# The PE gate matmul over the ring of gathered parts: operand view, dtype and output region

A Trainium2 kernel in Tile, reviewed for correctness before it was run.

## The reference

~~~python
import numpy as np
import jax
import jax.numpy as jnp
def _softmax(x, axis=-1):
    return jax.nn.softmax(x, axis=axis)
def _gelu(x):
    return jax.nn.gelu(x, approximate=True)
def _silu(x):
    return jax.nn.silu(x)
def _sigmoid(x):
    return jax.nn.sigmoid(x)
def _layernorm(x, axis=-1, eps=1e-05):
    m = jnp.mean(x, axis=axis, keepdims=True)
    v = jnp.var(x, axis=axis, keepdims=True)
    return (x - m) / jnp.sqrt(v + eps)
def _scatter_add(tgt, idx, src, axis=0):
    return tgt.at[idx].add(src)
def _segment_sum(src, seg, n):
    return jax.ops.segment_sum(src, seg, n)
kernel_name = 'mk_gnn_preln_d1_gnn_r8_3a1a56'
def setup_inputs(seed: int=0):
    np.random.seed(seed)
    _w = jnp.asarray
    def _rec_inputs():
        import jax
        import jax.numpy as jnp
        _gk = jax.random.key(seed)
        x = -0.0009044 + 1 * jax.random.normal(jax.random.fold_in(_gk, 1), (12500, 32), jnp.float32)
        src = jax.random.randint(jax.random.fold_in(_gk, 2), (400000,), 0, 12500, jnp.int32)
        dst = jax.random.randint(jax.random.fold_in(_gk, 3), (400000,), 0, 12500, jnp.int32)
        _o = jnp.argsort(dst, stable=True)
        src = src[_o]
        dst = dst[_o]
        edge_attr_32 = 0.000196303 + 1.00016 * jax.random.normal(jax.random.fold_in(_gk, 11), (400000, 32), jnp.float32)
        return (x, src, dst, edge_attr_32)
    x, src, dst, edge_attr_32 = _rec_inputs()
    def _L0_gnn_setup():
        import jax, jax.numpy as jnp
        import numpy as np
        N_NODES = 6250
        N_EDGES = 100000
        X_DIM = 32
        E_DIM = 32
        HID = 64
        OUT = 32
        key = jax.random.key(seed)
        ks = jax.random.split(key, 6)
        x = jax.random.normal(ks[0], (N_NODES, X_DIM), dtype=jnp.float32)
        edge_index = jax.random.randint(ks[1], (2, N_EDGES), 0, N_NODES, dtype=jnp.int64)
        edge_attr = jax.random.normal(ks[2], (N_EDGES, E_DIM), dtype=jnp.float32)
        in_dim = 2 * X_DIM + E_DIM
        W1 = jax.random.normal(ks[3], (in_dim, HID), dtype=jnp.float32) * (1.0 / np.sqrt(in_dim))
        b1 = jnp.zeros((HID,), dtype=jnp.float32)
        W2 = jax.random.normal(ks[4], (HID, OUT), dtype=jnp.float32) * (1.0 / np.sqrt(HID))
        b2 = jnp.zeros((OUT,), dtype=jnp.float32)
        return {'x': x, 'edge_index': edge_index, 'edge_attr': edge_attr, 'W1': W1, 'b1': b1, 'W2': W2, 'b2': b2}
    _L0_gnn_all = _L0_gnn_setup()
    _L0_gnn_in = {k: v for k, v in _L0_gnn_all.items() if k in ('W1', 'b1', 'W2', 'b2')}
    del _L0_gnn_all
    return {'x': x, 'src': src, 'dst': dst, 'edge_attr_32': edge_attr_32, 'L0_gnn_W1': _L0_gnn_in['W1'], 'L0_gnn_b1': _L0_gnn_in['b1'], 'L0_gnn_W2': _L0_gnn_in['W2'], 'L0_gnn_b2': _L0_gnn_in['b2']}
def reference(x, src, dst, edge_attr_32, L0_gnn_W1, L0_gnn_b1, L0_gnn_W2, L0_gnn_b2):
    import jax
    import jax.numpy as jnp
    def _L0_gnn_ref(x, edge_index, edge_attr, W1, b1, W2, b2):
        import jax, jax.numpy as jnp
        import numpy as np
        N_NODES = 6250
        N_EDGES = 100000
        X_DIM = 32
        E_DIM = 32
        HID = 64
        OUT = 32
        num_nodes = x.shape[0]
        rol, col = (edge_index[0], edge_index[1])
        e_feat = jnp.concatenate([x[rol], x[col], edge_attr], axis=-1)
        h = jax.nn.relu(e_feat @ W1 + b1)
        v = h @ W2 + b2
        x_cand = jax.ops.segment_max(v, col, num_segments=num_nodes)
        return jnp.maximum(x_cand, x[:, -v.shape[-1]:])
    edge_index = jnp.stack([src, dst])
    h = jnp.maximum(_layernorm(x, axis=-1), 0.0)
    x = x + _L0_gnn_ref(h, edge_index, edge_attr_32, L0_gnn_W1, L0_gnn_b1, L0_gnn_W2, L0_gnn_b2)
    return x
_drawn_inputs = setup_inputs
def setup_inputs(seed=0):
    import zlib
    import numpy as np
    out = dict(_drawn_inputs(seed))
    spreads = {'L0_gnn_b1': (0.0, 0.1), 'L0_gnn_b2': (0.0, 0.1)}
    factors = {}
    for name, (base, spread) in spreads.items():
        noise = np.random.default_rng([zlib.crc32(name.encode()), seed]).standard_normal(out[name].shape)
        drawn = base * np.exp(spread * noise) if base else spread * noise
        out[name] = jnp.asarray(drawn.astype(out[name].dtype))
    for name, factor in factors.items():
        out[name] = (out[name] * factor).astype(out[name].dtype)
    return out
~~~

## The kernel before

This version passed the check below.

~~~python
from contextlib import ExitStack
import concourse.bass as bass
import concourse.tile as tile
from concourse import mybir
from concourse.masks import make_identity
from concourse._compat import with_exitstack
F32 = mybir.dt.float32
F32R = mybir.dt.float32r
F16 = mybir.dt.float16
BF16 = mybir.dt.bfloat16
I32 = mybir.dt.int32
AF = mybir.ActivationFunctionType
ALU = mybir.AluOpType
AX = mybir.AxisListType
DRAM = bass.MemoryType.DRAM
PSUM = bass.MemoryType.PSUM
SP = mybir.EngineType.SP
PE = mybir.EngineType.PE
DVE = mybir.EngineType.DVE
ACT = mybir.EngineType.Activation
POOL = mybir.EngineType.Pool
P = 128
N = 12500
E = 400000
D = 32
HID = 64
NT = 98
NP = P * NT
NS = 4
W = 32
C = 512
J = C // P
K = C // D
NCH = 196
S = NCH * C
SE = E // NS
TS = S // P
EP = NS * S
KEYS = 4
LOAD = 4
A1 = 7
A0 = NT // A1
MM = 4
MMC = range(NCH - 1)
SOME = 3
AHEAD = 4
BLOCK = 14
NB = NCH // BLOCK
FIRST = 16
PIECE = 2 * A0
GP = 3
RING = 24
GATES = (0, 3, 6)
ROUND = 12582912.0
LOW = 1e30
BY_ACT = range(A1 - 2, A1)
ZERO = 392
WEIGHTS = 6 * HID + D + P + 1
EPS = 1e-5
def ap(t, offset, dims):
    return bass.AP(tensor=t.tensor, offset=t.offset + offset, ap=dims)
@with_exitstack
def gnn_kernel(ctx, tc, x, src, src_mm, src_t, dst, dst_ext, lo, lo_c, ends_b, edge_attr, weights, w1, w2, b2, out):
    nc = tc.nc
    const = ctx.enter_context(tc.tile_pool(name="const", bufs=1))
    dram = ctx.enter_context(tc.tile_pool(name="dram", bufs=1, space=DRAM))
    gathered = ctx.enter_context(tc.tile_pool(name="gathered", bufs=RING))
    h_d = dram.tile([NP, D], F32, name="h_d")
    q_d = dram.tile([NP, HID], F32, name="q_d")
    pen_d = dram.tile([EP], BF16, name="pen_d")
    top_d = [dram.tile([NP, D], F32, name=f"top_d{k}") for k in range(2)]
    key_d = dram.tile([len(MMC) * MM * P], F16, name="key_d")
    acc_d = dram.tile([NP, D], F32, name="acc_d")
    v_d = dram.tile([P, D], F32, name="v_d")
    xs = const.tile([P, NT, D], F32, name="xs")
    x_v = x.rearrange("(p t) f -> p t f", p=P)
    h_v = h_d.rearrange("(p t) f -> p t f", p=P)
    pieces = [slice(k, min(k + PIECE, NT)) for k in range(0, NT, PIECE)]
    nc.scalar.dma_start(xs[:, pieces[GP]], x_v[:, pieces[GP]])
    for k in range(GP):
        (nc.sync, nc.scalar)[k % 2].dma_start(xs[:, pieces[k]], x_v[:, pieces[k]])
    src_i = const.tile([P, NCH, K], I32, name="src_i")
    nc.sync.dma_start(src_i.rearrange("p c t -> p (c t)"), src)
    lo_i = const.tile([1, NCH, NS], I32, name="lo_i")
    nc.sync.dma_start(lo_i, lo_c.rearrange("(o c) s -> o c s", o=1))
    ident = const.tile([P, P], F32, name="ident")
    make_identity(nc, ident)
    counts = const.tile([P, W + A1 + A0], F32, name="counts")
    nc.gpsimd.iota(counts[:, :W], pattern=[[1, W]], base=1, channel_multiplier=0,
                   allow_small_or_imprecise_dtypes=True)
    nc.gpsimd.iota(counts[:, W:W + A1], pattern=[[1, A1]], base=0, channel_multiplier=A1,
                   allow_small_or_imprecise_dtypes=True)
    nc.gpsimd.iota(counts[:, W + A1:], pattern=[[1, A0]], base=0, channel_multiplier=0,
                   allow_small_or_imprecise_dtypes=True)
    below = const.tile([P, NCH], F32, name="below")
    for s in range(NS):
        nc.gpsimd.iota(below[s * W:(s + 1) * W], pattern=[[0, NCH]], base=0, channel_multiplier=-1,
                       allow_small_or_imprecise_dtypes=True)
    key_n = const.tile([P, A1], F32, name="key_n")
    nc.gpsimd.iota(key_n, pattern=[[-1, A1]], base=0, channel_multiplier=-A1,
                   allow_small_or_imprecise_dtypes=True)
    hs = const.tile([P, 2, A1, D, A0], F32R, name="hs")
    place_k = const.tile([P, len(MMC) * MM], F32, name="place_k")
    wt = const.tile([P, WEIGHTS], F32, name="wt")
    nc.scalar.dma_start(wt, weights)
    wq = wt[:, 0:4 * HID]
    w1a = wt[:, 4 * HID:5 * HID]
    w1c = wt[:, 5 * HID:6 * HID]
    w2x = wt[:, 6 * HID:6 * HID + D]
    b2r = wt[:, 6 * HID + D:6 * HID + D + P]
    b1c = wt[:, 6 * HID + D + P:WEIGHTS]
    ones = const.tile([P, 1], F32, name="ones")
    nc.gpsimd.memset(ones, 1.0)
    bad = const.tile([P, NB + 1, 2], F32, name="bad")
    nc.gpsimd.memset(bad[:, NB], 0.0)
    general_i = const.tile([1, 1], I32, name="general_i")
    all_parts = []
    gh = {}
    def gather(c, first=0, stop=None):
        n = min(K - MM * (c in MMC), (SE - c * C) // D)
        parts = gh.setdefault(c, [])
        for k in list(range(0, n, SOME))[first:stop]:
            parts.append(gathered.tile([P, SOME, D], F32, name="gh"))
            all_parts.append(parts[-1])
            for i in range(min(SOME, n - k)):
                nc.gpsimd.indirect_dma_start(
                    out=parts[-1][:, i, :], out_offset=None, in_=h_d[:, :],
                    in_offset=bass.IndirectOffsetOnAxis(ap=src_i[:, c, k + i:k + i + 1], axis=0))
    def gather_pair(a, first, stop):
        for x in range(2):
            if a + x < NCH:
                gather(a + x, max(first - J * x, 0), max(stop - J * x, 0) if x == 0 or stop < 2 * J else None)
    def gate(po):
        if len(all_parts) >= RING:
            old = all_parts[len(all_parts) - RING][:, 0, 0:1]
            nc.tensor.matmul(po[0:1, 0:1], old, old, start=True, stop=True)
    early = ctx.enter_context(tc.tile_pool(name="early", bufs=2))
    early_ps = ctx.enter_context(tc.tile_pool(name="early_ps", bufs=1, space=PSUM))
    ctx.enter_context(tc.manual_schedule(engines={SP, PE, DVE, ACT, POOL}))
    consts = early_ps.tile([P, C], F32, name="consts")[:, :W + A1 + A0]
    count_ps, key_ps, place_ps = consts[:, :W], consts[:, W:W + A1], consts[:, W + A1:]
    nc.vector.tensor_copy(consts, counts)
    keys = {}
    hots = {}
    masks = {}
    mm_rows = {}
    hts = {}
    loaded_b, ats = {}, {}
    def group(out, of, last=None):
        nc.vector.tensor_scalar(out, of, 1.0 / A0, 0.5 / A0 - 0.5, op0=ALU.mult, op1=ALU.add)
        nc.vector.tensor_scalar(out, out, ROUND, None, op0=ALU.add)
        nc.vector.tensor_scalar(out if last is None else last, out, ROUND, None, op0=ALU.subtract)
    def places(start, stop):
        se = src_i[:, MMC.start + start:MMC.start + stop, K - MM:]
        pk = place_k.rearrange("p (c m) -> p c m", m=MM)[:, start:stop]
        group(pk, se)
        nc.vector.scalar_tensor_tensor(pk, pk, -float(A0), se, op0=ALU.mult, op1=ALU.add)
    def load_keys(c, queue=nc.scalar):
        if c in MMC and c % KEYS == 0:
            n = min(KEYS, MMC.stop - c)
            kb = early.tile([P, KEYS, MM * P], F16, name="kb", bufs=2)
            queue.dma_start(kb[:, :n], ap(key_d, (c - MMC.start) * MM * P,
                                           [[0, P], [MM * P, n], [1, MM * P]]))
            for k in range(n):
                keys[c + k] = kb[:, k]
    def hot_of(c):
        if c not in hots:
            hots[c] = early.tile([P, A1, MM * P], F32R, name="hot", bufs=2)
        return hots[c]
    def one_hots(c, start, stop):
        if c not in MMC:
            return
        n = stop - start
        nc.vector.tensor_tensor(hot_of(c)[:, start:stop], keys[c][:, None, :].to_broadcast([P, n, MM * P]),
                                key_ps[:, start:stop, None].to_broadcast([P, n, MM * P]), op=ALU.is_equal)
    def one_hots_act(c, groups=BY_ACT):
        if c not in MMC:
            return
        for k in groups:
            away = early.tile([P, MM * P], F32, name="away", bufs=2)
            nc.scalar.activation(away, keys[c], AF.Square, bias=key_n[:, k:k + 1])
            nc.scalar.activation(hot_of(c)[:, k], away, AF.Relu, bias=ones, scale=-1.0)
    def mask_of(c):
        if c in MMC:
            masks[c] = early.tile([P, MM, A0], F32, name="mask", bufs=2)
            nc.vector.tensor_tensor(
                masks[c], place_ps[:, None, :].to_broadcast([P, MM, A0]),
                place_k[:, (c - MMC.start) * MM:(c - MMC.start + 1) * MM, None].to_broadcast([P, MM, A0]),
                op=ALU.is_equal)
    def tile(c, m, held=False):
        if c not in MMC:
            return
        if m == 0:
            mm_rows[c] = early.tile([P, MM, D], F32, name="gm", bufs=6)
        hot = hots[c]
        e = slice(m * P, (m + 1) * P)
        po = early_ps.tile([P, C], F32, name="pv", bufs=3)[:, :D * A0]
        if held:
            gate(po)
        for k in range(A1):
            for part in range(2):
                nc.tensor.matmul(po, hot[:, k, e], hs[:, part, k].rearrange("p f a -> p (f a)"),
                                 start=(k == 0 and part == 0), stop=(k == A1 - 1 and part == 1))
        of_group = po.rearrange("p (f a) -> p f a", a=A0)
        one = early.tile([P, D, A0], F32, name="one", bufs=2)
        nc.vector.tensor_tensor(one, of_group, masks[c][:, m, None, :].to_broadcast([P, D, A0]), op=ALU.mult)
        nc.vector.tensor_reduce(mm_rows[c][:, m, :], one, axis=AX.X, op=ALU.max)
    def to_features(c, part):
        if c >= NCH:
            return
        if c not in hts:
            hts[c] = early.tile([P, K, D], F32, name="ht", bufs=4)
        ht = hts[c]
        n = min(K - MM * (c in MMC), (SE - c * C) // D)
        if part < J:
            r = slice(part * SOME, min((part + 1) * SOME, n))
            if r.start < n:
                nc.vector.transpose(ht[:, r].rearrange("p k e -> p (k e)"),
                                    gh[c][part][:, :r.stop - r.start].rearrange("p k f -> p (k f)"))
        elif c in MMC:
            nc.vector.transpose(ht[:, n:].rearrange("p k e -> p (k e)"),
                                mm_rows.pop(c).rearrange("p k f -> p (k f)"))
        elif n < K:
            nc.vector.memset(ht[:, n:], 0.0)
    def load_block(b, queue=nc.scalar):
        edges = early.tile([P, 2, NS * BLOCK, J], I32, name="di")
        queue.dma_start(edges, dst[:, b])
        ends = early.tile([P, 2, NS * BLOCK], I32, name="ends")
        queue.dma_start(ends, ap(ends_b, b * 2 * NS * BLOCK, [[0, P], [NS * BLOCK, 2], [1, NS * BLOCK]]))
        loaded_b[b] = edges[:, 0], edges[:, 1], ends[:, 0], ends[:, 1]
    def make_block(b):
        di, dn, lo_b, hi_b = loaded_b.pop(b)
        at = ats[b] = early.tile([P, NS * BLOCK, J], F32, name="at")
        step = early.tile([P, NS * BLOCK, J], F32, name="step", bufs=1)
        wide = early.tile([P, NS * BLOCK], F32, name="wide", bufs=1)
        nc.vector.tensor_tensor(at, di, lo_b[:, :, None].to_broadcast([P, NS * BLOCK, J]), op=ALU.subtract)
        nc.vector.tensor_tensor(step, di, dn, op=ALU.is_gt)
        nc.vector.tensor_reduce(bad[:, b, 0:1], step, axis=AX.XY, op=ALU.max)
        nc.vector.tensor_tensor(step, di, dn, op=ALU.not_equal)
        nc.vector.scalar_tensor_tensor(at, at, 1.0, step, op0=ALU.add, op1=ALU.mult)
        nc.vector.tensor_tensor(wide, hi_b, lo_b, op=ALU.subtract)
        nc.vector.tensor_reduce(bad[:, b, 1:2], wide, axis=AX.X, op=ALU.max)
    again = src_i.rearrange("p c t -> p (c t)").bitcast(F32).rearrange("p (t f) -> p t f", f=D)
    with tc.tile_pool(name="nodes", bufs=1) as pool, tc.tile_pool(name="nodes_ps", bufs=2, space=PSUM) as ps:
        sp = pool.tile([P, len(MMC) * MM], I32, name="sp")
        nc.scalar.dma_start(sp, src_mm)
        load_block(0, nc.sync)
        zero = early.tile([P, ZERO], F32, name="zero", bufs=1)
        nc.gpsimd.memset(zero, 0.0)
        h = pool.tile([P, NT, D], F32, name="h")
        sq = pool.tile([P, NT, D], F32, name="sq")
        eps = pool.tile([P, 1], F32, name="eps")
        nc.gpsimd.memset(eps, EPS)
        half = pool.tile([P, pieces[GP].stop - pieces[GP].start, D // 2], F32, name="half")
        lo_w = pool.tile([P, NCH], I32, name="lo_w")
        nc.scalar.dma_start(lo_w, ap(lo, 0, [[NCH, NS], [0, W], [1, NCH]]))
        shares = [(nc.gpsimd if k == GP else nc.vector, pool.tile([P, 2, PIECE], F32, name=f"st{k}"), r)
                  for k, r in enumerate(pieces)]
        def total(v, out, of):
            if v is nc.vector:
                v.tensor_reduce(out, of, axis=AX.X, op=ALU.add)
                return
            k = D // 2
            v.tensor_tensor(half, of[:, :, :k], of[:, :, k:], op=ALU.add)
            while k > 2:
                k //= 2
                v.tensor_tensor(half[:, :, :k], half[:, :, :k], half[:, :, k:2 * k], op=ALU.add)
            v.tensor_tensor(out[:, :, None], half[:, :, 0:1], half[:, :, 1:2], op=ALU.add)
        for k in (0, 1, GP, 2):
            v, st, r = shares[k]
            n = r.stop - r.start
            total(v, st[:, 0, :n], xs[:, r])
            mean = st[:, 0, :n, None].to_broadcast([P, n, D])
            if v is nc.vector:
                v.scalar_tensor_tensor(h[:, r], mean, -1.0 / D, xs[:, r], op0=ALU.mult, op1=ALU.add)
            else:
                v.tensor_scalar(st[:, 0, :n], st[:, 0, :n], 1.0 / D, None, op0=ALU.mult)
                v.tensor_tensor(h[:, r], xs[:, r], mean, op=ALU.subtract)
            nc.scalar.activation(sq[:, r], h[:, r], AF.Square)
        for v, st, r in shares:
            n = r.stop - r.start
            total(v, st[:, 1, :n], sq[:, r])
            nc.scalar.activation(st[:, 0, :n], st[:, 1, :n], AF.Sqrt, scale=1.0 / D, bias=eps)
        for v, st, r in shares:
            n = r.stop - r.start
            nc.vector.reciprocal(st[:, 1, :n], st[:, 0, :n])
            factor = st[:, 1, :n, None].to_broadcast([P, n, D])
            nc.vector.scalar_tensor_tensor(h[:, r], h[:, r], 0.0, factor, op0=ALU.max, op1=ALU.mult)
            nc.sync.dma_start(h_v[:, r], h[:, r])
        for c in range(2):
            gather(c)
        q_v = q_d.rearrange("(p t) o -> p t o", p=P)
        steps = [[(k, min(4, NT - k)) for k in range(t, min(t + 16, NT), 4)] for t in range(0, NT, 16)]
        hts_q = []
        def q_transpose(i):
            fours = steps[i]
            rows = fours[0][1] * D
            hp = ps.tile([P, 4, P], F32, name="hp")
            for j, (k, n) in enumerate(fours):
                nc.tensor.transpose(hp[:n * D, j], h[:, k:k + n].rearrange("p t f -> p (t f)"), ident)
            hts_q.append(pool.tile([P, 4, P], F32, name="hq", bufs=2))
            nc.vector.tensor_copy(hts_q[i][:rows, :len(fours)], hp[:rows, :len(fours)])
        def q_multiply(i):
            fours = steps[i]
            qs = pool.tile([P, 16, HID], F32, name="qs", bufs=4)
            for j in range(0, len(fours), 2):
                two = fours[j:j + 2]
                pp = ps.tile([P, 8, HID], F32, name="pp", bufs=2)
                for m, (k, n) in enumerate(two):
                    nc.tensor.matmul(pp[:, 4 * m:4 * m + n].rearrange("p t o -> p (t o)"), hts_q[i][:n * D, j + m],
                                     wq[:n * D, :n * HID], start=True, stop=True)
                k, n = two[0][0] - fours[0][0], sum(n for _, n in two)
                nc.scalar.activation(qs[:, k:k + n], pp[:, :n], AF.Copy)
            k, n = fours[0][0], sum(n for _, n in fours)
            nc.sync.dma_start(q_v[:, k:k + n], qs[:, :n])
        def parts_of(k):
            r = pieces[k]
            g = slice(r.start // A0, r.stop // A0)
            return [h[:, r].rearrange("p (g a) f -> p g a f", a=A0)] + \
                [hs[:, part, g].rearrange("p g f a -> p g a f") for part in range(2)]
        def split_1(k):
            hr, h1, _ = parts_of(k)
            nc.scalar.activation(h1, hr, AF.Copy)
        def split_2(k):
            hr, h1, h2 = parts_of(k)
            nc.vector.tensor_tensor(h2, hr, h1, op=ALU.subtract)
        for k in range(2):
            split_1(k)
            q_transpose(k)
        key = pool.tile([P, len(MMC) * MM], F32, name="key")
        key16 = pool.tile([P, len(MMC) * MM], F16, name="key16")
        group(key, sp, key16)
        nc.sync.dma_start(key_d.rearrange("(p e) -> p e", p=P), key16)
        load_keys(0, nc.sync)
        de = pool.tile([P, EP // P + 1], I32, name="de")
        nc.sync.dma_start(de, ap(dst_ext, 0, [[EP // P, P], [1, EP // P + 1]]))
        for i in range(len(steps)):
            q_multiply(i)
            if i + 2 < len(steps):
                q_transpose(i + 2)
            if i < len(pieces):
                split_2(i)
                if i + 2 < len(pieces):
                    split_1(i + 2)
        one_hots(0, 0, BY_ACT.start)
        one_hots_act(0)
        places(0, FIRST)
        mask_of(0)
        nc.vector.tensor_tensor(below, below, lo_w, op=ALU.subtract)
        pen = pool.tile([P, EP // P], BF16, name="pen")
        for k in range(0, EP // P, EP // P // 4):
            r = slice(k, k + EP // P // 4)
            nc.vector.tensor_tensor(pen[:, r], de[:, k + 1:k + 1 + EP // P // 4], de[:, r], op=ALU.not_equal)
            nc.scalar.activation(pen[:, r], pen[:, r], AF.Copy, scale=-LOW)
        nc.sync.dma_start(pen_d.rearrange("(p e) -> p e", p=P), pen)
        tile(0, 0)
        to_features(0, 0)
        one_hots_act(1, range(3, A1))
        one_hots(1, 0, 3)
        mask_of(1)
        for m in range(1, MM):
            tile(0, m)
            to_features(0, m)
        to_features(0, J)
    ea_v = edge_attr.rearrange("s f e -> (s f) e")
    with tc.tile_pool(name="edges", bufs=3) as pool, tc.tile_pool(name="edges_ps", bufs=1, space=PSUM) as ps:
        loaded = {}
        windows = {}
        ofs = {}
        bases = {}
        def load(c, queue=nc.scalar):
            if c % LOAD == 0:
                n = min(LOAD, NCH - c) * C
                ea = pool.tile([P, LOAD * C], F32, name="ea", bufs=2)
                nc.sync.dma_start(ea[:, :n], ea_v[:, c * C:c * C + n])
                db = pool.tile([P, LOAD * C], I32, name="db", bufs=2)
                pb = pool.tile([P, LOAD * C], BF16, name="pb", bufs=2)
                queue.dma_start(db[:, :n], ap(dst_ext, 1 + c * C, [[S, NS], [0, D], [1, n]]))
                queue.dma_start(pb[:, :n], ap(pen_d, c * C, [[S, NS], [0, D], [1, n]]))
                for k in range(c, min(c + LOAD, NCH)):
                    loaded[k] = [t[:, (k - c) * C:(k - c + 1) * C] for t in (ea, db, pb)]
            if c % 2 == 0:
                _, base = nc.values_load_multi_w_load_instructions(
                    lo_i[0:1, c:c + 2], engines=[SP], min_val=0, max_val=N,
                    skip_runtime_bounds_check_because="dst is a node, or N where the host pads")
                for k in range(2):
                    bases[c + k] = base[k * NS:(k + 1) * NS]
            qw = pool.tile([P, HID], F32, name="qw", bufs=8)
            for s in range(NS):
                nc.sync.dma_start(qw[s * W:(s + 1) * W, :], q_d[bass.ds(bases[c][s], W), :])
            windows[c] = qw, bases.pop(c)
        def window_hots(c):
            of = ofs[c] = pool.tile([P, C], F32, name="of", bufs=3)
            nc.scalar.activation(of, loaded[c][1], AF.Square, bias=below[:, c:c + 1])
            nc.scalar.activation(of, of, AF.Relu, bias=ones, scale=-1.0)
        def lasts(c):
            last = pool.tile([P, J, NS, W], F32, name="last", bufs=2)
            at = ats[c // BLOCK].rearrange("p (s c) j -> p s c j", s=NS)[:, :, c % BLOCK].rearrange("p s j -> p j s")
            nc.vector.tensor_tensor(last, count_ps[:, None, None, :].to_broadcast([P, J, NS, W]),
                                    at[:, :, :, None].to_broadcast([P, J, NS, W]), op=ALU.is_equal)
            return last
        def leave_1(c, sm):
            px = early_ps.tile([P, C], F32, name="pv", bufs=3).rearrange("p (j q) -> p j q", j=J)
            for j in range(J):
                nc.tensor.transpose(px[:, j, :], sm[:, j * P:(j + 1) * P], ident)
            so = pool.tile([P, J, P], F32, name="so", bufs=2)
            nc.vector.tensor_tensor(so, px, b2r[:, None, :].to_broadcast([P, J, P]), op=ALU.add)
            return so
        def leave_2(c, so, last):
            pw = early_ps.tile([P, C], F32, name="pv", bufs=3)[:, :2 * D]
            for j in range(J):
                for g in range(2):
                    nc.tensor.matmul(pw[g * 2 * W:(g + 1) * 2 * W],
                                     last[:, j, 2 * g:2 * g + 2].rearrange("p s w -> p (s w)"),
                                     so[:, j, g * 2 * D:(g + 1) * 2 * D], start=(j == 0), stop=(j == J - 1))
            wo = pool.tile([P, 2 * D], F32, name="wo")
            nc.scalar.activation(wo, pw, AF.Copy)
            _, base = windows.pop(c)
            for s in range(NS):
                g = slice(s * W, (s + 1) * W)
                nc.sync.dma_start(top_d[s % 2][bass.ds(base[s], W), :], wo[g, s % 2 * D:(s % 2 + 1) * D])
        def into_ph(ph, pairs, start, stop):
            for s in range(NS):
                g = slice(s * D, (s + 1) * D)
                for x, (w, e) in enumerate(pairs):
                    nc.tensor.matmul(ph[s][x * HID:(x + 1) * HID], w[g], e[g], start=start, stop=stop)
        def edges_into(c):
            if c < NCH:
                ph = [ps.tile([P, C], F32, name=f"ph{s}") for s in range(NS)]
                into_ph(ph, [(w1c, loaded[c + x][0]) for x in range(2)], True, False)
                return ph
        def windows_into(c, ph):
            if c < NCH:
                into_ph(ph, [(windows[c + x][0], ofs.pop(c + x)) for x in range(2)], False, False)
        for c in range(AHEAD):
            load(c, nc.sync)
        make_block(0)
        for c in range(2):
            window_hots(c)
        one_hots_act(2)
        for m in range(MM):
            tile(1, m)
            to_features(1, m)
            if m < 2:
                one_hots(2, *((0, 2), (2, BY_ACT.start))[m])
        to_features(1, J)
        for t in top_d:
            nc.scalar.dma_start(ap(t, 0, [[NT * D, P], [ZERO, NT * D // ZERO], [1, ZERO]]),
                                zero[:, None, :].to_broadcast([P, NT * D // ZERO, ZERO]))
        mask_of(2)
        ph = edges_into(0)
        windows_into(0, ph)
        sm = None
        leave = lambda: None
        for c in range(0, NCH, 2):
            a, b = c + 2, c + 3
            gather_pair(a, GATES[0], GATES[1])
            load_keys(a + 2)
            for k in range(c + AHEAD, min(c + AHEAD + 2, NCH)):
                load(k)
            b_next = (c + 3 * AHEAD) // BLOCK
            if c % LOAD and b_next < NB and b_next not in ats and b_next not in loaded_b:
                load_block(b_next)
            tile(a, 0)
            to_features(a, 0)
            ht = [hts.pop(c + x).rearrange("p k e -> p (k e)") for x in range(2)]
            into_ph(ph, [(w1a, ht[x]) for x in range(2)], False, True)
            hid = []
            for s in range(NS):
                hid.append(pool.tile([P, C], F32, name="hid", bufs=6))
                nc.scalar.activation(hid[s], ph[s], AF.Relu, bias=b1c)
            for k in range(a, min(a + 2, NCH)):
                window_hots(k)
            one_hots_act(b)
            one_hots(b, 0, 2)
            tile(a, 1)
            to_features(a, 1)
            one_hots(b, 2, BY_ACT.start)
            mask_of(b)
            tile(a, 2, held=True)
            gather_pair(a, GATES[1], GATES[2])
            to_features(a, 2)
            last = [lasts(c)]
            ph = edges_into(a)
            pv = [early_ps.tile([P, C], F32, name="pv", bufs=3) for x in range(2)]
            for s in range(NS):
                for x in range(2):
                    g = slice(x * HID, (x + 1) * HID)
                    nc.tensor.matmul(pv[x][s * D:(s + 1) * D], w2x[g], hid[s][g], start=True, stop=True)
            windows_into(a, ph)
            leave()
            sms = []
            for x in range(2):
                before = -LOW if sm is None else sm[:, C - 1:C]
                sm = pool.tile([P, C], F32, name="sm", bufs=3)
                nc.vector.tensor_tensor_scan(sm, loaded.pop(c + x)[2], pv[x], before, op0=ALU.add, op1=ALU.max)
                sms.append(sm)
            tile(a, 3)
            one_hots_act(a + 2)
            to_features(a, 3)
            to_features(a, J)
            so = leave_1(c, sms[0])
            last.append(lasts(c + 1))
            tile(b, 0, held=True)
            gather_pair(a, GATES[2], 2 * J)
            if a == NCH - 2:
                nc.gpsimd.tensor_tensor(again.rearrange("p (g a) f -> p g a f", a=A0),
                                        hs[:, 0].rearrange("p g f a -> p g a f"),
                                        hs[:, 1].rearrange("p g f a -> p g a f"), op=ALU.add)
            to_features(b, 0)
            one_hots(a + 2, 0, 2)
            leave_2(c, so, last[0])
            tile(b, 1)
            to_features(b, 1)
            so = leave_1(c + 1, sms[1])
            one_hots(a + 2, 2, BY_ACT.start)
            mask_of(a + 2)
            tile(b, 2)
            to_features(b, 2)
            if c == 2 * AHEAD:
                places(FIRST, len(MMC))
            if (c + 4) % BLOCK == 0 and (c + 4) // BLOCK < NB:
                make_block((c + 4) // BLOCK)
            tile(b, 3, held=True)
            to_features(b, 3)
            to_features(b, J)
            if c == (NB - 1) * BLOCK:
                nc.vector.tensor_scalar(bad[:, :NB, 1], bad[:, :NB, 1], float(W), None, op0=ALU.is_ge)
                nc.vector.tensor_tensor(bad[0:1, NB], lo_i[:, NCH - 1, :2], lo_i[:, 0, 2:], op=ALU.subtract)
                nc.vector.tensor_scalar(bad[0:1, NB], bad[0:1, NB], float(-W), None, op0=ALU.is_gt)
                worst = pool.tile([P, 1], F32, name="worst", bufs=1)
                nc.vector.tensor_reduce(worst, bad, axis=AX.XY, op=ALU.max)
                bp = early_ps.tile([P, C], F32, name="pv", bufs=3)[0:1, 0:1]
                nc.tensor.matmul(bp, worst, ones, start=True, stop=True)
                nc.vector.tensor_copy(general_i, bp)
            leave = lambda c=c + 1, so=so, last=last[1]: leave_2(c, so, last)
        leave()
    with tc.tile_pool(name="out", bufs=1) as pool:
        acc = pool.tile([P, NT, D], F32, name="acc")
        part = pool.tile([P, NT, D], F32, name="part")
        top_v = [t.rearrange("(p t) f -> p t f", p=P) for t in top_d]
        flag = nc.values_load(general_i[0:1, 0:1], min_val=0, max_val=P)
        with tc.If(flag > 0):
            with tc.tile_pool(name="general", bufs=1) as gp, tc.tile_pool(name="general_ps", bufs=1, space=PSUM) as ps:
                acc_v = acc_d.rearrange("(p t) f -> p (t f)", p=P)
                nc.vector.memset(acc, 0.0)
                nc.sync.dma_start(acc_v, acc.rearrange("p t f -> p (t f)"))
                lower = gp.tile([P, P], F32, name="lower")
                nc.gpsimd.iota(lower, pattern=[[-1, P]], base=0, channel_multiplier=1,
                               allow_small_or_imprecise_dtypes=True)
                nc.vector.tensor_scalar(lower, lower, 0.0, None, op0=ALU.is_gt)
                w1f = gp.tile([3 * D, HID], F32, name="w1f")
                nc.sync.dma_start(w1f, w1)
                w2f = gp.tile([HID + 1, D], F32, name="w2f")
                nc.sync.dma_start(w2f[:HID], w2)
                nc.sync.dma_start(w2f[HID:], b2[None, :])
                hid = gp.tile([HID + 1, P], F32, name="hid1")
                nc.vector.memset(hid[HID:], 1.0)
                dst_t = dst_ext[1:1 + EP].rearrange("(s t p) -> s t p", s=NS, p=P)
                ea_t = edge_attr.rearrange("s f (t p) -> s t f p", p=P)
                with tc.For_i(0, TS, 1) as i:
                    for s in range(NS):
                        d_ap = dst_t[s, bass.ds(i, 1), :]
                        dc = gp.tile([P, 1], I32, name="dc")
                        dr = gp.tile([P, P], I32, name="dr")
                        sc = gp.tile([P, 1], I32, name="sc")
                        nc.sync.dma_start(dc, d_ap.rearrange("o p -> p o"))
                        nc.sync.dma_start(dr, d_ap.to_broadcast([P, P]))
                        nc.sync.dma_start(sc, src_t[s, bass.ds(i, 1), :].rearrange("o p -> p o"))
                        xg = gp.tile([P, 2 * D], F32, name="xg")
                        for k, idx in ((0, sc), (1, dc)):
                            nc.gpsimd.indirect_dma_start(
                                out=xg[:, k * D:(k + 1) * D], out_offset=None, in_=h_d[:, :],
                                in_offset=bass.IndirectOffsetOnAxis(ap=idx[:, :1], axis=0))
                        xt = gp.tile([3 * D, P], F32, name="xt")
                        nc.sync.dma_start(xt[2 * D:], ea_t[s, bass.ds(i, 1)].rearrange("o f p -> (o f) p"))
                        pg = ps.tile([2 * D, P], F32, name="pg")
                        nc.tensor.transpose(pg, xg, ident)
                        nc.vector.tensor_copy(xt[:2 * D], pg)
                        p1 = ps.tile([HID, P], F32, name="p1")
                        nc.tensor.matmul(p1, w1f, xt, start=True, stop=True)
                        nc.scalar.activation(hid[:HID], p1, AF.Relu, bias=b1c[:HID])
                        p2 = ps.tile([P, D], F32, name="p2")
                        nc.tensor.matmul(p2, hid, w2f, start=True, stop=True)
                        ve = gp.tile([P, D], F32, name="ve")
                        nc.vector.tensor_copy(ve, p2)
                        nc.sync.dma_start(v_d, ve)
                        sb = gp.tile([P, P, D], F32, name="sb")
                        nc.sync.dma_start(sb, v_d[None, :, :].to_broadcast([P, P, D]))
                        dcf = gp.tile([P, 1], F32, name="dcf")
                        nc.vector.tensor_copy(dcf, dc)
                        eq = gp.tile([P, P], F32, name="eq")
                        nc.vector.tensor_scalar(eq, dr, dcf, None, op0=ALU.is_equal)
                        nc.vector.tensor_tensor(sb, sb, eq[:, :, None].to_broadcast([P, P, D]), op=ALU.mult)
                        top = gp.tile([P, D], F32, name="top")
                        nc.vector.tensor_reduce(top, sb.rearrange("p j f -> p f j"), axis=AX.X, op=ALU.max)
                        nc.vector.tensor_tensor(eq, eq, lower, op=ALU.mult)
                        rep = gp.tile([P, 1], F32, name="rep")
                        nc.vector.tensor_reduce(rep, eq, axis=AX.X, op=ALU.max)
                        nc.vector.scalar_tensor_tensor(rep, rep, float(NP), dcf, op0=ALU.mult, op1=ALU.add)
                        to = gp.tile([P, 1], I32, name="to")
                        nc.vector.tensor_copy(to, rep)
                        old = gp.tile([P, D], F32, name="old")
                        nc.gpsimd.indirect_dma_start(
                            out=old, out_offset=None, in_=acc_d[:, :],
                            in_offset=bass.IndirectOffsetOnAxis(ap=dc[:, :1], axis=0))
                        nc.vector.tensor_tensor(top, top, old, op=ALU.max)
                        nc.gpsimd.indirect_dma_start(
                            out=acc_d[:, :], out_offset=bass.IndirectOffsetOnAxis(ap=to[:, :1], axis=0),
                            in_=top, in_offset=None, bounds_check=NP - 1, oob_is_err=False)
                nc.sync.dma_start(acc.rearrange("p t f -> p (t f)"), acc_v)
                nc.vector.memset(part, 0.0)
                for t, of in zip(top_v, (acc, part)):
                    nc.sync.dma_start(t, of)
        for r in pieces:
            nc.sync.dma_start(acc[:, r], top_v[0][:, r])
            nc.scalar.dma_start(part[:, r], top_v[1][:, r])
        out_v = out.rearrange("(p t) f -> p t f", p=P)
        for r in pieces:
            nc.vector.tensor_tensor(acc[:, r], acc[:, r], part[:, r], op=ALU.max)
            nc.vector.tensor_tensor(acc[:, r], acc[:, r], again[:, r], op=ALU.max)
            nc.vector.tensor_tensor(acc[:, r], acc[:, r], xs[:, r], op=ALU.add)
            nc.sync.dma_start(out_v[:, r], acc[:, r])
def kernel(x, src, dst, edge_attr_32, L0_gnn_W1, L0_gnn_b1, L0_gnn_W2, L0_gnn_b2):
    import numpy as np
    import concourse.bacc as bacc
    from concourse.bass_utils import run_bass_kernel_spmd
    x, src, dst, ea = (np.asarray(a) for a in (x, src, dst, edge_attr_32))
    xp = np.zeros((NP, D), x.dtype)
    xp[:N] = x
    def stripes(a, fill):
        out = np.full((NS, S) + a.shape[1:], fill, a.dtype)
        out[:, :SE] = a.reshape((NS, SE) + a.shape[1:])
        return out
    sp = stripes(src, 0)
    dp = stripes(dst, N)
    dn = np.full((NS, S), N, dst.dtype)
    dn[:, :SE - 1] = dp[:, 1:SE]
    dn[:, SE - 1] = NP
    ep = stripes(ea, 0)
    sc = np.ascontiguousarray(sp.reshape(NS, NCH, K, D).transpose(1, 2, 0, 3).reshape(NCH, K, P))
    sm = sc[MMC.start:MMC.stop, K - MM:]
    w1, w2 = np.asarray(L0_gnn_W1), np.asarray(L0_gnn_W2)
    wt = np.zeros((P, WEIGHTS), w1.dtype)
    for a in range(4):
        g = slice(a * D, (a + 1) * D)
        wt[g, a * HID:(a + 1) * HID] = w1[D:2 * D]
        wt[g, 4 * HID:5 * HID] = w1[:D]
        wt[g, 5 * HID:6 * HID] = w1[2 * D:]
        wt[:, 6 * HID + (1 + a) * D:6 * HID + (2 + a) * D] = np.asarray(L0_gnn_b2)
    for a in range(2):
        g = slice(a * HID, (a + 1) * HID)
        wt[g, 6 * HID:6 * HID + D] = w2
        wt[g, WEIGHTS - 1] = np.asarray(L0_gnn_b1)
    arrays = {
        "x": xp,
        "src": np.ascontiguousarray(sc.transpose(2, 0, 1).reshape(P, NCH * K)),
        "src_mm": np.ascontiguousarray(sm.reshape(P, len(MMC) * MM)),
        "src_t": sp.reshape(NS, TS, P),
        "dst": np.ascontiguousarray(np.stack([a.reshape(NS, NB, BLOCK, J, P) for a in (dp, dn)])
                                    .transpose(5, 2, 0, 1, 3, 4).reshape(P, NB, 2, NS * BLOCK, J)),
        "dst_ext": np.concatenate([np.full(1, N, dst.dtype), dp.reshape(-1)]),
        "lo": np.ascontiguousarray(dp[:, ::C]),
        "lo_c": np.ascontiguousarray(dp[:, ::C].T),
        "ends": np.ascontiguousarray(np.stack([dp[:, ::C], dp[:, np.minimum(np.arange(C, S + 1, C), SE) - 1]])
                                     .reshape(2, NS, NB, BLOCK).transpose(2, 0, 1, 3)),
        "edge_attr": np.ascontiguousarray(ep.transpose(0, 2, 1)),
        "weights": wt,
        "w1": np.ascontiguousarray(L0_gnn_W1),
        "w2": np.ascontiguousarray(L0_gnn_W2),
        "b2": np.ascontiguousarray(L0_gnn_b2),
    }
    nc = bacc.Bacc("TRN2", target_bir_lowering=False, num_devices=1)
    args = [
        nc.dram_tensor(f"in_{name}", a.shape, mybir.dt.from_np(a.dtype), kind="ExternalInput").ap()
        for name, a in arrays.items()
    ]
    args.append(nc.dram_tensor("out_0", (NP, D), F32, kind="ExternalOutput").ap())
    with tile.TileContext(nc) as tc:
        gnn_kernel(tc, *args)
    r = run_bass_kernel_spmd(nc, [{f"in_{name}": a for name, a in arrays.items()}], core_ids=[0])
    return r.results[0]["out_0"][:N]
~~~

## The change

The gate is a throwaway matmul that ties the next gather into a ring slot to a chosen point in the PE stream. The change makes it read every row of the part that leaves the ring next, instead of one fp32 column of its first gathered row. It views the part as bf16 and takes the upper half of each float. That gives one cheap non-fp32 matmul on ordinary finite numbers, which touches the output of all three gathers in the part. The result lands in a PSUM tile that the real one-hot matmuls overwrite next.

~~~diff
--- before.py
+++ after.py
@@ -131,10 +131,11 @@
             if a + x < NCH:
                 gather(a + x, max(first - J * x, 0), max(stop - J * x, 0) if x == 0 or stop < 2 * J else None)
     def gate(po):
         if len(all_parts) >= RING:
-            old = all_parts[len(all_parts) - RING][:, 0, 0:1]
-            nc.tensor.matmul(po[0:1, 0:1], old, old, start=True, stop=True)
+            old = all_parts[len(all_parts) - RING].rearrange("p k f -> p (k f)").bitcast(BF16)
+            old = old.rearrange("p (k two) -> p k two", two=2)[:, :, 1]
+            nc.tensor.matmul(po[:SOME * D, 0:1], old, old[:, 0:1], start=True, stop=True)
     early = ctx.enter_context(tc.tile_pool(name="early", bufs=2))
     early_ps = ctx.enter_context(tc.tile_pool(name="early_ps", bufs=1, space=PSUM))
     ctx.enter_context(tc.manual_schedule(engines={SP, PE, DVE, ACT, POOL}))
     consts = early_ps.tile([P, C], F32, name="consts")[:, :W + A1 + A0]
~~~

## The check

The check is the build for the chip, then a run in the instruction-level simulator with its race detector on. The run must end, and the outputs must be finite and agree with the reference within bounds. The ways it can end:

A. it passes
B. a data race: two accesses to the same memory (SBUF, PSUM or DRAM) that nothing orders, a PSUM bank conflict among them
C. a semaphore race: a wait that different increments can meet, or an increment or clear that is not ordered with a wait and can change what the wait sees
D. deadlock or hang: instructions wait on each other for ever, whether the build finds the cycle, the simulator stops, or the run times out
E. NaN or inf turns up in an output or on the way
F. wrong values: finite, but they differ from the reference by more than the check allows
G. a read of memory that was never written or still holds another tile's data, or an access out of bounds
H. the build refuses the kernel: no space, an operand or instruction that the hardware rules do not allow, or a check of the builder such as low-precision accumulation
I. the chip stops the program with an error

## The review, before the run

Only `gate(po)` changes. What matters is what it now reads, what it writes, and whether the wider read adds a cycle or a stale access.

**View.** A part is `[P, SOME, D]` F32, so 96 floats per partition. Flattened and bitcast it becomes 192 bf16 elements. `"p (k two) -> p k two"` with index 1 leaves `[P, 96]` with step 2. On a little-endian layout, index 1 is the upper half of each float: sign, exponent and top mantissa bits. A low half could decode as a bf16 NaN; an upper half of a finite float cannot. The h rows are finite and non-negative, so the 128-term sums are finite. The start is 2 bytes into a word. The Trainium skill's page "SBUF — State Buffer" requires only element alignment, and bf16 meets it.

**Shapes.** lhsT is `[128, 96]`, rhs is `old[:, 0:1]` = `[128, 1]`, and out is `po[:96, 0:1]`. The dtypes match and the output is fp32 in PSUM. M = 96 from partition 0 is legal. A width-changing bitcast is new in this file; the existing `.bitcast(F32)` on `src_i` keeps the size. This and the strided stationary operand are the least trusted places, as build questions.

**Unwritten bytes.** The old gate needed only row 0; the new one needs all three rows.
- For c in MMC (0..194), n = 16 − 4 = 12, so there are four parts of three gathers each, all full.
- Chunk 195 has n = (100000 − 99840) // 32 = 5, so parts of 3 and 2. The second part has an unwritten row.
- That part is index 781, the last of 782. The last gate that runs is `tile(194, 2, held=True)`, with len = 8 + 4·192 + 3 = 779, so it reads index 755 (chunk 188, full).
- The two later held calls in that trip are for chunk 195, and `if c not in MMC: return` comes before the gate. The trip with a = 196 returns as well.

The short part is never read.

**Slot ownership.** When the gate is written, parts 0..len−1 have been issued. Part len−24 still holds its slot. A later gather that takes its slot must wait for the gate through the tile's release. The first gates are at c = 2 (len 24, part 0) and c = 4 (len 27, part 3; len 30, part 6). PE and POOL are both in `manual_schedule`, so code order holds.

**Deadlock.** The gate now waits for three gathers rather than one. They lie 24 parts back, two or three trips earlier or before the loop, and DVE's `to_features` already needed all three. Their own slot waits point to the uses of earlier parts. No edge points forward.

**Semaphores.** DVE transposes already wait on all three gathers of a part with later gathers in flight, so the new PE waits are of a kind the passing version uses. Tile generates them. A bf16 matmul has a separate weight load that reads `old`, so the waits must cover it. That is the normal lowering, not something this kernel does by hand.

**PSUM.** The gate is the first write to a fresh `pv` tile, so it takes the slot wait against the previous readers. It now touches three quadrants of that bank instead of one, but the release covers the whole tile. The first real matmul has `start=(k == 0 and part == 0)` over all 128 partitions and 448 columns. By the Trainium skill's page "PSUM — Partial Sum Buffer", that clears the bank's written bits and overwrites, so the junk in column 0 is gone before DVE reads `of_group`. Both writes are on PE, in order. Banks are unchanged: consts 1, pv 3, ph 4, total 8.

**Concurrent readers.** DVE transposes and the gate both only read the part, so there is no conflict.

**Numerics.** No consumed value depends on the gate, so bf16 truncation reaches no output.

Chances: A 89%, B 2%, C 1%, D 2%, E 1%, F 1%, G 1%, H 3%, I 0%.

Forecast: A.

## The result

The version passed the check. It also gave the right result on a Trainium2 chip.

## An earlier try

An earlier version of this change produced NaN or inf:

~~~text
NonfiniteError: the PE array's copy of I-1466's weights has 19 nan elements, 0.115966796875%
~~~

From that version to this one:

~~~diff
--- before.py
+++ after.py
@@ -132,8 +132,9 @@
                 gather(a + x, max(first - J * x, 0), max(stop - J * x, 0) if x == 0 or stop < 2 * J else None)
     def gate(po):
         if len(all_parts) >= RING:
-            old = all_parts[len(all_parts) - RING].rearrange("p k f -> p (k f)").bitcast(BF16)[:, :P]
-            nc.tensor.matmul(po[:, 0:1], old, old[:, 0:1], start=True, stop=True)
+            old = all_parts[len(all_parts) - RING].rearrange("p k f -> p (k f)").bitcast(BF16)
+            old = old.rearrange("p (k two) -> p k two", two=2)[:, :, 1]
+            nc.tensor.matmul(po[:SOME * D, 0:1], old, old[:, 0:1], start=True, stop=True)
     early = ctx.enter_context(tc.tile_pool(name="early", bufs=2))
     early_ps = ctx.enter_context(tc.tile_pool(name="early_ps", bufs=1, space=PSUM))
     ctx.enter_context(tc.manual_schedule(engines={SP, PE, DVE, ACT, POOL}))
~~~

## Why

**Numbers in the weights.** `gathered.tile([P, SOME, D], F32, name="gh")` viewed as BF16 puts two elements in each float. `[:, :, 1]` keeps the half with the sign, the exponent and the top mantissa bits. That half can be NaN or inf only if the float is. The gathered rows of `h_d` are finite, and taking half the bits does not round, so it cannot overflow.

The earlier try decides this point. It took `.bitcast(BF16)[:, :P]`, the first 128 elements, which are both halves of 64 floats. The tool reported "19 nan elements, 0.115966796875%", and 19 / 16384 is exactly that fraction, so the operand is the 128 × 128 one. The count fits low halves:
- There are 64 · 128 = 8192 of them.
- Roughly half belong to zeros, because `h` is clamped at 0.0.
- A random low half has all eight exponent bits set once in 256.

That gives about 16. Even if an unwritten row were read as fp32 NaN, it would have put a NaN or inf pattern in at least its 32 · 128 = 4096 upper halves, so a never-written row does not explain 19. Index 0 in place of index 1 would select only the low halves (not run).

The NaN was refused in the weights. No output needed to contain it, since the gate's product is thrown away.

**Throwaway result.** The gate writes `po[:SOME * D, 0:1]` with `start=True`. The one-hot matmuls follow on the same engine, beginning with `start=(k == 0 and part == 0)` over all 128 partitions. Per the Trainium skill's "PSUM — Partial Sum Buffer", that first matmul clears the written bits of its bank and overwrites. DVE reads `of_group` only after the group. A gate issued in the middle of the group would clear those bits and lose partial sums (not run).

**Which part is read.** From part 24 on, a part takes a slot that an earlier part has released. When a gate is written, `len(all_parts) - RING` names the oldest part that still holds a slot. Counting the loop, the first gate is in trip c = 2 at `tile(b, 3, held=True)` with 24 parts, and reads part 0. The last is `tile(194, 2, held=True)` with 779 parts, and reads part 755, of chunk 188. That part has three written rows. The only short part is 781, of chunk 195, and no gate can reach it: with 782 parts in all, `len(all_parts) - RING` is at most 758.

**Order.** In code order the three gathers of the old part come first, then its DVE transpose, then the gate, then the gather that takes the slot. For `tile(a, 2, held=True)` the part is 4a − 21, the last of chunk a − 6, which was transposed three trips earlier (for a = 6, before the loop). The gate waits for earlier gathers and for the earlier users of its `pv` slot, and the later gather waits for the gate, so no wait points forward. The run ended with the race detector on.

**Not settled.** The two versions differ in columns, rows covered and output rows at once. The NaN count, not a one-line experiment, ties the fault to the low halves. No timings are shown, so whether the new gate is cheaper is unknown.

## On a chip

This version also gave the right result on a Trainium2 chip, so its values are not in doubt for that run. What stays open is whether a chip would object to NaN weights in a product that is overwritten, since the earlier try is shown only with a tool error; for that, nothing shown.

## The review in hindsight

The forecast was right. The deciding step was in the paragraph on the view: "A low half could decode as a bf16 NaN; an upper half of a finite float cannot." The NaN count of the earlier try points to that difference.

One argument is right as it stands but settles wrong values, not NaN or inf. The numerics paragraph says "No consumed value depends on the gate, so bf16 truncation reaches no output." The same sentence holds for the earlier try, which failed, because the tool rejects non-finite weights whether or not their product is used. For NaN or inf the step on the view carries the conclusion; the one on consumers does not bear on it. The count of parts, including the short part 781 that no gate reads, agrees with the clean run.

## What to carry to other kernels

When fp32 data is viewed as bf16, check which half of each word every operand element takes: low halves can be arbitrary bits, and about one random pattern in 256 has a NaN or inf exponent. A matmul whose result is overwritten still has its weights checked for finite numbers by the simulator, so "nobody reads it" does not excuse them. When such a read is widened over a ring buffer, count which slots it reaches and whether every row there was written.
